# Layer-0 attention epilogue and output-projection hand-offs: ScalarE evacuation in parts, GpSimd head-output schedule, statistics semaphore granularity, TensorE clock-keeping matmuls

A Trainium2 kernel in raw Bass, reviewed for correctness before it was run.

## The reference

~~~python
import numpy as np
import jax
import jax.numpy as jnp
def _softmax(x, axis=-1):
    return jax.nn.softmax(x, axis=axis)
def _gelu(x):
    return jax.nn.gelu(x, approximate=True)
def _silu(x):
    return jax.nn.silu(x)
def _sigmoid(x):
    return jax.nn.sigmoid(x)
def _layernorm(x, axis=-1, eps=1e-5):
    m = jnp.mean(x, axis=axis, keepdims=True)
    v = jnp.var(x, axis=axis, keepdims=True)
    return (x - m) / jnp.sqrt(v + eps)
def _scatter_add(tgt, idx, src, axis=0):
    return tgt.at[idx].add(src)
def _segment_sum(src, seg, n):
    return jax.ops.segment_sum(src, seg, n)
kernel_name = 'mk_conv_seq_d2_conv_nchw512_367a32'
def setup_inputs(seed: int = 0):
    np.random.seed(seed)
    _w = jnp.asarray
    def _rec_inputs():
        import jax
        import jax.numpy as jnp
        _gk = jax.random.key(seed)
        x = -0.0002928 + 1 * jax.random.normal(jax.random.fold_in(_gk, 1), (8, 512, 32, 32), jnp.float32)
        return x
    x = _rec_inputs()
    def _L0_conv_setup():
        import jax, jax.numpy as jnp
        import numpy as np
        NHEAD = 8
        GROUPS = 32
        EPS = 1e-05
        def group_norm(x, scale, bias):
            b, c, h, w = x.shape
            xg = x.reshape(b, GROUPS, c // GROUPS, h, w)
            mu = xg.mean(axis=(2, 3, 4), keepdims=True)
            var = xg.var(axis=(2, 3, 4), keepdims=True)
            xg = (xg - mu) * jax.lax.rsqrt(var + EPS)
            return xg.reshape(b, c, h, w) * scale[None, :, None, None] + bias[None, :, None, None]
        key = jax.random.key(seed)
        ks = jax.random.split(key, 3)
        B, C, H, W = (8, 512, 32, 32)
        s = 0.02
        return {'x': jax.random.normal(ks[0], (B, C, H, W), jnp.float32), 'gn1_scale': jnp.ones((C,), jnp.float32), 'gn1_bias': jnp.zeros((C,), jnp.float32), 'w_qkv': jax.random.normal(ks[1], (3 * C, C), jnp.float32) * s, 'b_qkv': jnp.zeros((3 * C,), jnp.float32), 'w_proj': jax.random.normal(ks[2], (C, C), jnp.float32) * s, 'b_proj': jnp.zeros((C,), jnp.float32), 'gn2_scale': jnp.ones((C,), jnp.float32), 'gn2_bias': jnp.zeros((C,), jnp.float32)}
    _L0_conv_all = _L0_conv_setup()
    _L0_conv_in = {k: v for k, v in _L0_conv_all.items() if k in ('gn1_scale', 'gn1_bias', 'w_qkv', 'b_qkv', 'w_proj', 'b_proj', 'gn2_scale', 'gn2_bias', )}
    del _L0_conv_all
    def _L1_conv_setup():
        import jax, jax.numpy as jnp
        import numpy as np
        def _weight_norm(v, g):
            return g[:, None] * v / jnp.linalg.norm(v, axis=1, keepdims=True)
        key = jax.random.key(seed)
        k0, k1, k2 = jax.random.split(key, 3)
        B, C, H, W = (4, 512, 64, 64)
        x = jax.random.normal(k0, (B, C, H, W), dtype=jnp.float32)
        v_qkv = jax.random.normal(k1, (3 * C, C), dtype=jnp.float32) * 0.02
        g_qkv = jnp.ones((3 * C,), dtype=jnp.float32)
        v_out = jax.random.normal(k2, (C, C), dtype=jnp.float32) * 0.02
        g_out = jnp.ones((C,), dtype=jnp.float32)
        return {'x': x, 'v_qkv': v_qkv, 'g_qkv': g_qkv, 'v_out': v_out, 'g_out': g_out}
    _L1_conv_all = _L1_conv_setup()
    _L1_conv_in = {k: v for k, v in _L1_conv_all.items() if k in ('v_qkv', 'g_qkv', 'v_out', 'g_out', )}
    del _L1_conv_all
    return {
        "x": x,
        "L0_conv_gn1_scale": _L0_conv_in["gn1_scale"],
        "L0_conv_gn1_bias": _L0_conv_in["gn1_bias"],
        "L0_conv_w_qkv": _L0_conv_in["w_qkv"],
        "L0_conv_b_qkv": _L0_conv_in["b_qkv"],
        "L0_conv_w_proj": _L0_conv_in["w_proj"],
        "L0_conv_b_proj": _L0_conv_in["b_proj"],
        "L0_conv_gn2_scale": _L0_conv_in["gn2_scale"],
        "L0_conv_gn2_bias": _L0_conv_in["gn2_bias"],
        "L1_conv_v_qkv": _L1_conv_in["v_qkv"],
        "L1_conv_g_qkv": _L1_conv_in["g_qkv"],
        "L1_conv_v_out": _L1_conv_in["v_out"],
        "L1_conv_g_out": _L1_conv_in["g_out"],
    }
def reference(x, L0_conv_gn1_scale, L0_conv_gn1_bias, L0_conv_w_qkv, L0_conv_b_qkv, L0_conv_w_proj, L0_conv_b_proj, L0_conv_gn2_scale, L0_conv_gn2_bias, L1_conv_v_qkv, L1_conv_g_qkv, L1_conv_v_out, L1_conv_g_out):
    import jax
    import jax.numpy as jnp
    def _L0_conv_ref(x, gn1_scale, gn1_bias, w_qkv, b_qkv, w_proj, b_proj, gn2_scale, gn2_bias):
        import jax, jax.numpy as jnp
        import numpy as np
        NHEAD = 8
        GROUPS = 32
        EPS = 1e-05
        def group_norm(x, scale, bias):
            b, c, h, w = x.shape
            xg = x.reshape(b, GROUPS, c // GROUPS, h, w)
            mu = xg.mean(axis=(2, 3, 4), keepdims=True)
            var = xg.var(axis=(2, 3, 4), keepdims=True)
            xg = (xg - mu) * jax.lax.rsqrt(var + EPS)
            return xg.reshape(b, c, h, w) * scale[None, :, None, None] + bias[None, :, None, None]
        b, c, h, w = x.shape
        n = h * w
        ch = c // NHEAD
        hn = group_norm(x, gn1_scale, gn1_bias)
        qkv = jnp.einsum('bchw,oc->bohw', hn, w_qkv) + b_qkv[None, :, None, None]
        qkv = qkv.reshape(b * NHEAD, 3 * ch, n)
        q, k, v = jnp.split(qkv, 3, axis=1)
        scale = ch ** (-0.25)
        wgt = jnp.einsum('bct,bcs->bts', q * scale, k * scale)
        wgt = jax.nn.softmax(wgt, axis=-1)
        a = jnp.einsum('bts,bcs->bct', wgt, v).reshape(b, c, h, w)
        out = jnp.einsum('bchw,oc->bohw', a, w_proj) + b_proj[None, :, None, None]
        out = group_norm(out, gn2_scale, gn2_bias)
        return x + out
    def _L1_conv_ref(x, v_qkv, g_qkv, v_out, g_out):
        import jax, jax.numpy as jnp
        import numpy as np
        def _weight_norm(v, g):
            return g[:, None] * v / jnp.linalg.norm(v, axis=1, keepdims=True)
        B, C, H, W = x.shape
        w_qkv = _weight_norm(v_qkv, g_qkv)
        w_out = _weight_norm(v_out, g_out)
        xt = x.reshape(B, C, H * W)
        qkv = jnp.einsum('oc,bcn->bon', w_qkv, xt)
        rms = jnp.sqrt(jnp.mean(jnp.square(qkv), axis=1, keepdims=True)) + 0.0001
        qkv = qkv / rms
        q, k, v = jnp.split(qkv, 3, axis=1)
        scores = jnp.einsum('bci,bcj->bij', q, k) * C ** (-0.5)
        attn = jax.nn.softmax(scores, axis=-1)
        h = jnp.einsum('bij,bcj->bci', attn, v)
        h = jnp.einsum('oc,bcn->bon', w_out, h).reshape(B, C, H, W)
        return (x + h) * 2.0 ** (-0.5)
    def _gn(v, G=32, eps=1e-5):
        B_, C_, H_, W_ = v.shape
        g = v.reshape(B_, G, C_ // G, H_, W_)
        m = jnp.mean(g, axis=(2, 3, 4), keepdims=True)
        s = jnp.var(g, axis=(2, 3, 4), keepdims=True)
        return ((g - m) / jnp.sqrt(s + eps)).reshape(v.shape)
    def _ln_c(v, eps=1e-6):
        m = jnp.mean(v, axis=1, keepdims=True)
        s = jnp.var(v, axis=1, keepdims=True)
        return (v - m) / jnp.sqrt(s + eps)
    def _ln_t(v, eps=1e-5):
        m = jnp.mean(v, axis=-1, keepdims=True)
        s = jnp.var(v, axis=-1, keepdims=True)
        return (v - m) / jnp.sqrt(s + eps)
    def _to_tokens(v):
        B_, C_, H_, W_ = v.shape
        return v.reshape(B_, C_, H_ * W_).transpose(0, 2, 1)
    def _from_tokens(t, like):
        B_, C_, H_, W_ = like.shape
        return t.transpose(0, 2, 1).reshape(B_, C_, H_, W_)
    x = _L0_conv_ref(x, L0_conv_gn1_scale, L0_conv_gn1_bias, L0_conv_w_qkv, L0_conv_b_qkv, L0_conv_w_proj, L0_conv_b_proj, L0_conv_gn2_scale, L0_conv_gn2_bias)
    x = _L1_conv_ref(x, L1_conv_v_qkv, L1_conv_g_qkv, L1_conv_v_out, L1_conv_g_out)
    return x
_drawn_inputs = setup_inputs
def setup_inputs(seed=0):
    import zlib
    import numpy as np
    out = dict(_drawn_inputs(seed))
    spreads = {'L0_conv_gn1_scale': (1.0, 0.6),
     'L0_conv_gn1_bias': (0.0, 0.1),
     'L0_conv_b_qkv': (0.0, 0.1),
     'L0_conv_b_proj': (0.0, 0.1),
     'L0_conv_gn2_scale': (1.0, 0.2),
     'L0_conv_gn2_bias': (0.0, 0.1),
     'L1_conv_g_qkv': (1.0, 0.2),
     'L1_conv_g_out': (1.0, 0.2)}
    factors = {}
    for name, (base, spread) in spreads.items():
        noise = np.random.default_rng([zlib.crc32(name.encode()), seed]).standard_normal(out[name].shape)
        drawn = base * np.exp(spread * noise) if base else spread * noise
        out[name] = jnp.asarray(drawn.astype(out[name].dtype))
    for name, factor in factors.items():
        out[name] = (out[name] * factor).astype(out[name].dtype)
    return out
~~~

## The kernel before

This version passed the check below.

Parts that the change does not touch are left out, as marked.

~~~python
import concourse.bass as bass
from concourse import mybir
from contextlib import ExitStack
B, C, N = 8, 512, 1024
HEADS = 8
CH = C // HEADS
P = 128
KB = C // P
NT = N // P
HALF = 512
PAIRS = HEADS // 2
UNITS0 = HEADS * 2
UNITS = UNITS0 + 2
STEPS0 = 4 * UNITS0
GN_EPS = 1e-5
RMS_EPS = 1e-4
RES = 2.0 ** -0.5
f32 = mybir.dt.float32
f32r = mybir.dt.float32r
ACT = mybir.ActivationFunctionType
ALU = mybir.AluOpType
AX = mybir.AxisListType
QK_STEPS = (5, 7, 9, 11)
def qk_part(step):
    if step % 16 in QK_STEPS and step < STEPS0 - 16:
        return 4 * (step // 16 + 1) + QK_STEPS.index(step % 16)
    return None
# ... lines 28 to 31 left out
A_STEPS = (47, 49, 51, 53, 57, 60)
BIG = [("qk", j) for j in range(4)] + [("v", i) for i in range(3)]
for _step in range(STEPS0):
    if qk_part(_step) is not None:
        BIG.append(("qk", qk_part(_step)))
    BIG.append(("s", _step))
BIG += [("proj", k) for k in range(KB)] + [("gna", 0), ("gnb", 0)] + [("g", k) for k in range(KB)]
BIG += [("y", 0), ("y", 1), ("y", 2), ("y", 3), ("u", 0), ("u", 1), ("u", 2), ("r", 0)]
BIG += [("u", s) for s in range(3, NT)] + [("s1", t) for t in range(5)]
BIG += [("gna", 1), ("s1", 5), ("gnb", 1), ("s1", 6), ("s1", 7)]
NBIG = len(BIG)
assert NBIG % 2 == 0
HI = [key for key in BIG if key[0] in ("v", "qk", "y", "u")]
BIG_LAST = [key for key in BIG if key not in (("gna", 1), ("gnb", 1))]
SETUP_BIG = 3 * KB
BIG_BASE = SETUP_BIG
DVE_LINKS = 16
SCALE0 = float(CH) ** -0.5
SCALE1 = float(C) ** -0.5
XC_PARTS = [(0, slice(0, HALF)), (0, slice(HALF, N))] + [(k, slice(0, N)) for k in range(1, KB)]
LAG = 5
KEEP_CLOCK = 20
CREDIT = 1
def build(nc, x, wv_t, wp_t, wqk_t, v_qkv, v_out, wo_t, vecs, consts, out):
    ctx = ExitStack()
    with ctx:
        def sb(name, shape, dt=f32):
            return ctx.enter_context(nc.sbuf_tensor(name, shape, dt))
        def ps(name, cols):
            return ctx.enter_context(nc.psum_tensor(name, [P, cols], f32))
        def sem(name):
            return ctx.enter_context(nc.semaphore(name))
        d_wv = nc.dram_tensor("d_wv", [P, 4096], f32)
        d_wp = nc.dram_tensor("d_wp", [P, 4096], f32)
        d_qk = nc.dram_tensor("d_qk", [PAIRS, P, 2048], f32)
        d_g = nc.dram_tensor("d_g", [P, 4096], f32)
        d_m = nc.dram_tensor("d_m", [P, 4096], f32)
        d_u = nc.dram_tensor("d_u", [P, 4096], f32)
        X = sb("X", [P, KB, N])
        XA = sb("XA", [P, KB, N])
        HH = sb("HH", [P, KB, N], f32r)
        HL = sb("HL", [P, KB, N], f32r)
        VT = sb("VT", [P, NT, N], f32r)
        ST = sb("ST", [P, 10, N], f32r)
        PB = sb("PB", [P, 8, N])
        PT = sb("PT", [P, 4, 2, HALF], f32r)
        W = [sb("W0", [P, 4096], f32r), sb("W1", [P, 4096], f32r)]
        RB = sb("RB", [P, N])
# ... lines 80 to 83 left out
        small = sb("small", [P, 208])
        stats = small[:, 0:48].rearrange("p (k s) -> p k s", k=KB)
        mv = small[:, 48:56].rearrange("p (k s) -> p k s", k=KB)
        gmean, dev, cmean = small[:, 56:60], small[:, 60:64], small[:, 64:68]
# ... lines 88 to 93 left out
        expo = small[:, 192:208]
        bq, bk, bv = vec[:, 0:4], vec[:, 4:8], vec[:, 8:12]
        gs1, gb1, gs2, gb2, bp = (vec[:, 12 + 4 * i:16 + 4 * i] for i in range(5))
        g_l1 = vec[:, 32:48]
# ... lines 98 to 109 left out
        def stack(kind, head):
            return ST[:, {"q": 0, "kh": 2, "kl": 4}[kind] + head, :]
        def unstacked(kind, part):
            return ST[:, 6 + 2 * kind + part, :]
        w_full = [w[:, :].rearrange("p (h k n) -> p h k n", h=2, k=KB) for w in W]
# ... lines 115 to 201 left out
        def w1_block(j, start=0, stop=HALF):
            return PB[:, j // 2, HALF * (j % 2) + start:HALF * (j % 2) + stop]
        def qk_part_of(tile, part):
            return tile.rearrange("p (k n) -> p k n", k=KB)[:, :, P * part:P * part + P]
        def wqk_stage(i):
# ... lines 207 to 228 left out
        def _(sp):
# ... lines 230 to 236 left out
            for j in range(8):
                sp.dma_start(w1_block(j), v_qkv[j]).then_inc(s_in_l1, 16)
            sp.dma_start(XA[:, 0:2, :].rearrange("p a n -> p (a n)"), v_out).then_inc(s_in_vout, 16)
            sp.dma_start(X[:, 0:2, :].rearrange("p a n -> p (a n)"), wv_t).then_inc(s_in_l0, 16)
            sp.dma_start(X[:, 2:4, :].rearrange("p a n -> p (a n)"), wp_t).then_inc(s_in_l0, 16)
# ... lines 242 to 246 left out
            sp.wait_ge(s_split_lo, 6)
            sp.dma_start(XA[:], src_x(0)).then_inc(s_x_next, 16)
            def store_qk(i, done):
                sp.dma_start(d_qk[i], VT[:, 2 * i:2 * i + 2, :].rearrange("p a n -> p (a n)").bitcast(f32)).then_inc(done, 16)
            store_qk(0, s_stored_first)
            sp.dma_start(d_wp[:], W[1][:].bitcast(f32)).then_inc(s_stored_first, 16)
# ... lines 253 to 280 left out
            def body(b, last):
                sp.wait_ge(s_o_full, b * 24 + CREDIT)
                own_wait(sp)
                sp.dma_start(w_qk(1).rearrange("p h k n -> p (h k n)").bitcast(f32), d_qk[1]).then_inc(ld_qk[1], 16)
                stack_head(b, 0, 0)
                stack_head(b, 0, 1)
                sp.wait_ge(s_out_done, (b * 8 + CREDIT) * 16)
                own_wait(sp)
                sp.dma_start(X[:], src_x(b)).then_inc(s_x_res, 16)
# ... lines 290 to 300 left out
                stack_head(b, 3, 1)
                sp.wait_ge(s_big_full, big_count(b, ("proj", KB - 1)))
                own_wait(sp)
                sp.dma_start(W[1][:].bitcast(f32), d_m[:]).then_inc(s_ld_m, 16)
                if not last:
                    sp.wait_ge(s_xc_ready, (b + 1) * len(XC_PARTS))
                    sp.wait_ge(s_xc_hi, (b + 1) * len(XC_PARTS))
                    own_wait(sp)
                    sp.dma_start(XA[:], src_x(b + 1)).then_inc(s_x_next, 16)
                sp.wait_ge(s_big_full, big_count(b, ("g", KB - 1)))
                own_wait(sp)
# ... lines 312 to 320 left out
                for j in range(8):
                    sp.wait_ge(s_y_out, b * 8 + j + 1 + CREDIT)
                    own_wait(sp)
                    c, e = j // 4, j % 4
                    sp.dma_start(out[b].rearrange("(k p) n -> p k n", p=P)[:, e, HALF * c:HALF * c + HALF],
                                 X[:, e, HALF * c:HALF * c + HALF]).then_inc(s_out_done, 16)
            each_batch(sp, body)
            sp.wait_ge(s_out_done, (B * 8 + CREDIT) * 16)
        @block.tensor
        def _(pe):
            mm = nc.tensor.matmul
            def split_product(dst, stat, mov, ks):
# ... lines 333 to 337 left out
                return last
            def group_means(n, tile, bias, done):
                pe.wait_ge(s_gn_mean, n)
                last = mm(tile[:, 0:KB], gavg[:], mv[:, :, 0], start=True, stop=bias is None)
                if bias is not None:
                    last = mm(tile[:, 0:KB], gavg[:], bias, start=False, stop=True)
                last.then_inc(done, 1)
            def group_vars(n, tile, done):
                mm(tile[:, 0:KB], gavg[:], mv[:, :, 1], start=True, stop=False)
                pe.wait_ge(s_gn_var, n)
                mm(tile[:, 0:KB], gavg[:], dev, start=False, stop=True).then_inc(done, 1)
            pe.sem_inc(s_o_full, CREDIT)
            pe.wait_ge(s_in_wo, 16)
# ... lines 351 to 378 left out
            def body(b, last_batch):
                def released(key):
                    i = big_at(b, key)
                    if i >= 2:
                        kind, k = (BIG_LAST if last_batch else BIG)[i - 2]
                        reader, per = {"v": (s_v_ready, 5), "qk": (s_nat_ready, 16), "s": (s_exp_done, 72),
                                       "proj": (s_pr_ready, 4), "gna": (s_gn_var, 2), "gnb": (s_gn_veps, 2),
                                       "g": (s_prod_ready, 4), "r": (s_r_ready, 1),
                                       "y": (s_y_ready, 4), "u": (s_vp_ready, 8), "s1": (s_s1_ready, 8)}[kind]
                        pe.wait_ge(reader, b * per + k + (2 if kind in ("gna", "gnb") else 1))
                    return big[i % 2]
                pe.wait_ge(s_hn_ready, b * KB + KB)
# ... lines 391 to 397 left out
                def project_last_v(s):
                    if s == NT - 2:
                        pe.wait_ge(s_y_out, b * 8 + CREDIT)
                    split_product(ops[s % 2][:], lambda h, k: (HH, HL)[h][:, k, P * s:P * s + P],
                                  lambda h, k: w_full[0][:, h, k, :], range(KB)).then_inc(s_v_full, 1)
# ... lines 403 to 410 left out
                def transposes(u, s):
                    n = 8 * u + s
                    if s == 0:
                        pe.wait_ge(s_p_norm, b * 72 + 4 * u + 4)
                    if n >= 2:
                        pe.wait_ge(s_pt_ready, b * 144 + n - 1)
# ... lines 417 to 420 left out
                def values0(n):
                    u, s = n // 8, n % 8
                    if s == 0:
                        if u == 0:
                            pe.wait_ge(s_v_ready, b * 5 + 5)
                        elif u > 1:
                            pe.wait_ge(s_corr_done, b * 16 + u - 1)
                    pe.wait_ge(s_pt_ready, b * 144 + n + 1)
                    for part in range(2):
                        last = mm(ops[u % 2][:], VT[:, s, P * (u // 2):P * (u // 2) + P], pt_slot(u, s)[:, part, :],
                                  start=(s == 0 and part == 0), stop=(s == 7 and part == 1))
                    if s == 7:
                        last.then_inc(s_o_full, 1)
                def scores0(u, tb):
                    head = u // 2 % 2
# ... lines 436 to 450 left out
                for step in range(STEPS0 + LAG):
# ... lines 452 to 461 left out
                    if n > 0:
                        values0(n - 2)
                        values0(n - 1)
                values0(8 * UNITS0 - 2)
                values0(8 * UNITS0 - 1)
                pe.wait_ge(s_ld_wp, b * 16 + 16)
                pe.wait_ge(s_a_hi, b * 8 + 6)
                pe.wait_ge(s_a_lo, b * 6 + 6)
                def project_out(t, o, pairs):
                    for half in range(2):
                        if o == 0 and pairs == [PAIRS - 1]:
                            pe.wait_ge(s_a_hi, b * 8 + 7 + half)
                            pe.wait_ge(s_a_lo_last, b * 2 + 1 + half)
                        cols = slice(HALF * half, HALF * half + HALF)
                        for k in pairs:
                            for i, (wp, ap) in enumerate(((0, 0), (0, 1), (1, 0))):
                                last = mm(t[:, cols], w_full[1][:, wp, k, P * o:P * o + P], (HH, HL)[ap][:, k, cols],
                                          start=(k == 0 and i == 0), stop=(k == PAIRS - 1 and i == 2))
                        if half == 0 and pairs[-1] == PAIRS - 1:
                            last.then_inc(s_proj_half, 1)
                    return last
                tiles = [released(("proj", o)) for o in range(2)]
                for o in range(2):
                    project_out(tiles[o], o, range(PAIRS - 1))
                for o in range(2):
                    project_out(tiles[o], o, [PAIRS - 1]).then_inc(s_big_full, 1)
                for o in (2, 3):
                    project_out(released(("proj", o)), o, range(PAIRS)).then_inc(s_big_full, 1)
                group_means(2 * b + 2, released(("gna", 0)), bp, s_big_full)
                group_vars(2 * b + 2, released(("gnb", 0)), s_big_full)
                pe.wait_ge(s_corr_done, b * 16 + 16)
                for _ in range(KEEP_CLOCK):
                    mm(ops[1][:], VT[:, 0, 0:P], VT[:, 0, 0:HALF], start=True, stop=True)
                def from_x1(kind, k, slot, blocks=range(KB)):
                    t = released((kind, k))
                    for half in range(2):
                        if kind == "g" and (k or half):
                            pe.wait_ge(s_xc_lo, b * len(XC_PARTS) + k + 2)
                        elif kind == "g":
                            pe.wait_ge(s_xc_lo, b * len(XC_PARTS) + 1)
                        cols = slice(HALF * half, HALF * half + HALF)
                        last = split_product(t[:, cols], lambda h, j: w_full[slot][:, h, j, P * k:P * k + P],
                                             lambda h, j: (HH, HL)[h][:, j, cols], blocks)
                    last.then_inc(s_big_full, 1)
                def project_vp(s):
                    t = released(("u", s))
                    split_product(t[:, 0:HALF], lambda h, k: (HH, HL)[h][:, k, P * s:P * s + P],
                                  lambda h, k: w_full[0][:, h, k, :], range(KB)).then_inc(s_big_full, 1)
                pe.wait_ge(s_ld_g, b * 16 + 16)
                for k in range(KB):
                    from_x1("g", k, 0, range(k + 1))
                pe.wait_ge(s_ld_m, b * 16 + 16)
                from_x1("y", 0, 1)
                from_x1("y", 1, 1)
                t = ops[0]
                pe.wait_ge(s_a_done, b * 16 + 16)
                pe.wait_ge(s_prod_sum, b + 1)
                for s in range(NT):
                    last = mm(t[:, s:s + 1], PB[:, 4, P * s:P * s + P], ones[:, 0:1], start=True, stop=True)
                last.then_inc(s_sum_full, 1)
                from_x1("y", 2, 1)
# ... lines 523 to 527 left out
                pe.wait_ge(s_diag_ready, b + 1)
                for half in range(2):
                    cols = slice(HALF * half, HALF * half + HALF)
                    last = mm(t[:, cols], ones[:], PB[:, 0, cols], start=True, stop=True)
                last.then_inc(s_big_full, 1)
                for s in range(3, NT):
# ... lines 534 to 541 left out
                def values1(c, e, s):
                    use = 4 * c + e
                    if s == 0:
                        if use >= 2:
                            pe.wait_ge(s_y_out, b * 8 + use - 1 + CREDIT)
                    if e < 2:
                        pe.wait_ge(s_pt_ready, b * 144 + 8 * (UNITS0 + c) + s + 1)
                    ptb = pt_slot(UNITS0 + c, s)
                    for i, (vp, pp) in enumerate(((0, 0), (0, 1), (1, 0))):
# ... lines 551 to 553 left out
                    if s == 7:
                        last.then_inc(s_o_full, 1)
                pe.wait_ge(s_y_ready, b * 4 + 4)
                for i in range(4):
# ... lines 558 to 581 left out
        def _(act):
            act_fn = nc.scalar.activation
            def square_sums(n, src, col):
                if n > 1:
                    act.wait_ge(s_square_sum, n - 1)
                act_fn(RB[:, 0:HALF], src, ACT.Square, accum_out=ssq[:, col:col + 1]).then_inc(s_square_sum, 1)
            def product_hi(i):
                act.wait_ge(s_big_full, i + 1)
                if i == 2 * KB:
                    act.wait_ge(s_const_set, 1)
                for cols, factor in product_parts(i):
                    at = HALF * (i % KB)
                    last = act_fn(product_stage(i // KB)[:, at + cols.start:at + cols.stop], big[i % 2][:, cols],
                                  ACT.Copy, scale=factor)
                last.then_inc(s_prod_hi, 1)
            act.wait_ge(s_in_l1v, 4 * 16)
            for j in range(4):
                square_sums(j + 1, w1_block(8 + j), 8 + j)
            act.wait_ge(s_in_l1, 8 * 16)
            for j in range(8):
                square_sums(j + 5, w1_block(j), j)
                if j == 4:
                    product_hi(0)
            product_hi(1)
            act.wait_ge(s_in_vout, 16)
            for j in range(4):
                square_sums(j + 13, XA[:, j // 2, HALF * (j % 2):HALF * (j % 2 + 1)], 12 + j)
            product_hi(2)
            product_hi(3)
            act.wait_ge(s_in_l0, 32)
            for w, src in ((W[0], X[:, 0:2, :]), (W[1], X[:, 2:4, :])):
                act_fn(w[:, 0:2048], src.rearrange("p a n -> p (a n)"), ACT.Copy).then_inc(s_split_hi, 1)
            act.wait_ge(s_in_qk, 16 * PAIRS)
            for i in range(PAIRS):
                if i % 2 == 0:
# ... lines 617 to 625 left out
            def norm_hi(n):
                for k in range(KB):
                    act.wait_ge(s_hn_f, n * 4 + k + 1)
                    act_fn(HH[:, k, :], XA[:, k, :], ACT.Copy).then_inc(s_hn_hi, 1)
            norm_hi(0)
            product_hi(2 * KB + 2)
            product_hi(2 * KB + 3)
            def body(b, last_batch):
                def full(key):
                    act.wait_ge(s_big_full, big_count(b, key))
                    return big[big_at(b, key) % 2]
                def v_hi(i):
                    t = full(("v", i))
                    act_fn(v_heads(2 * i, 2 * i + 2)[:, :, 0:4:3, :], t[:, :].rearrange("p (q x d) -> p q x d", x=2, d=CH), ACT.Copy)\
                        .then_inc(s_big_hi, 1)
                def last_v_hi(s):
                    act.wait_ge(s_v_full, b * 2 + s - 5)
                    act_fn(v_heads(s, s + 1)[:, :, 0:4:3, :], ops[s % 2][:].rearrange("p (q x d) -> p q x d", x=2, d=CH),
                           ACT.Copy).then_inc(s_v_hi, 1)
                def qk_hi(j):
                    t = full(("qk", j))
                    pair, what, half = j // 4, j % 4 // 2, j % 2
                    if pair:
                        act.wait_ge(s_stack_a, (b * PAIRS + pair) * 96)
                        act.wait_ge(s_stack_b, (b * PAIRS + pair) * 96)
                    act_fn(unstacked(what, 0)[:, HALF * half:HALF * half + HALF], t[:, 0:HALF], ACT.Identity,
                           bias=(bq, bk)[what][:, pair:pair + 1])\
                        .then_inc(s_big_hi, 1)
                def exps(u, tb):
                    t = full(("s", 4 * u + tb))
                    act.wait_ge(s_row_max, b * 64 + 4 * u + tb + 1)
                    i = 4 * (u % 2) + tb
                    act_fn(PB[:, i, :], t[:], ACT.Exp, bias=negmax[:, i:i + 1], accum_out=rowsum[:, i:i + 1])\
                        .then_inc(s_exp_done, 1)
                def pt_hi(u, s):
                    n = 8 * u + s
                    act.wait_ge(s_t_full, b * 144 + n + 1)
                    act_fn(pt_slot(u, s)[:, 0, :], tps[n % 2][:], ACT.Copy).then_inc(s_pt_hi, 1)
                def corr(u):
                    act.wait_ge(s_o_full, b * 24 + u + 1 + CREDIT)
                    if u:
                        act.wait_ge(s_a_done, b * 16 + u)
                    lo, to = ((64, 0), (0, 64))[u // 2 % 2]
                    act_fn(RB[to:to + 64, 0:HALF], ops[u % 2][lo:lo + 64, :], ACT.Copy)
                    act_fn(RB[to:to + 64, HALF:N], ops[u % 2][to:to + 64, :], ACT.Identity,
                           bias=bv[to:to + 64, u // 4:u // 4 + 1]).then_inc(s_corr_done, 1)
                def a_hi(pair, half):
                    act.wait_ge(s_a_done, b * 16 + 4 * pair + half + 3)
                    cols = slice(HALF * half, HALF * half + HALF)
                    act_fn(HH[:, pair, cols], XA[:, pair, cols], ACT.Copy).then_inc(s_a_hi, 1)
                for j in range(4):
                    qk_hi(j)
                for i in range(3):
                    v_hi(i)
                for step in range(STEPS0 + LAG):
                    u, tb, n = step // 4, step % 4, 2 * (step - LAG)
                    if qk_part(step) is not None:
                        qk_hi(qk_part(step))
                    if n >= 0:
                        pt_hi(n // 8, n % 8)
                        pt_hi(n // 8, n % 8 + 1)
                    if tb == 2 and u >= 2:
                        corr(u - 2)
                    if step < STEPS0:
                        exps(u, tb)
                    if last_values(step):
                        last_v_hi(last_values(step))
                    for part in a_parts(step):
                        a_hi(*part)
                a_hi(3, 0)
                corr(UNITS0 - 1)
                a_hi(3, 1)
                for o in range(KB):
                    t = full(("proj", o))
                    if o == 0:
                        act.wait_ge(s_a_lo, b * 6 + 6)
                        act.wait_ge(s_a_lo_last, b * 2 + 2)
                    act.wait_ge(s_pr_stats, b * 4 + o + 1)
                    act_fn(XA[:, o, :], t[:], ACT.Identity, bias=bp[:, o:o + 1]).then_inc(s_pr_ready, 1)
                for i, (k, cols) in enumerate(XC_PARTS):
                    act.wait_ge(s_res_sum, b * len(XC_PARTS) + i + 1)
                    if i == 0:
                        act.wait_ge(s_coef_b, b + 1)
                    act_fn(HH[:, k, cols], XA[:, k, cols], ACT.Identity, bias=coefB[:, k:k + 1], scale=RES)\
                        .then_inc(s_xc_hi, 1)
                for k in range(KB):
                    t = full(("y", k))
                    act_fn(ST[:, k, :], t[:], ACT.Copy).then_inc(s_big_hi, 1)
                act.wait_ge(s_diag_ready, b + 1)
                for s in range(NT):
                    t = full(("u", s))
                    act_fn(VT[:, s, 0:HALF], t[:, 0:HALF], ACT.Copy, scale=rcol[:, s:s + 1])\
                        .then_inc(s_big_hi, 1)
                def exps1(i):
                    act.wait_ge(s_neg_ready, b * 8 + i + 1)
                    act_fn(PB[:, i, :], PB[:, i, :], ACT.Exp, bias=negmax[:, i:i + 1], scale=rcol[:, i:i + 1],
                           accum_out=rowsum[:, i:i + 1]).then_inc(s_exp_done, 1)
                for i in range(4):
                    exps1(i)
                for c in range(2):
                    for tb in range(4):
                        pt_hi(UNITS0 + c, 2 * tb)
                        pt_hi(UNITS0 + c, 2 * tb + 1)
                        if c == 0:
                            exps1(4 + tb)
                    if c == 0 and not last_batch:
                        norm_hi(b + 1)
            each_batch(act, body)
        @block.gpsimd
        def _(pool):
            nc.gpsimd.memset(expo[:, 0:8], 0.5)
            nc.gpsimd.memset(expo[:, 8:16], -0.5).then_inc(s_expo_set, 1)
            pool.wait_ge(s_expo_set, 1)
            for n, rows in ((4, slice(8, 12)), (12, slice(0, 8)), (16, slice(12, 16))):
                pool.wait_ge(s_square_sum, n)
                nc.gpsimd.tensor_tensor(rnorm[:, rows], ssq[:, rows], expo[:, 8:8 + rows.stop - rows.start], ALU.pow)\
                  .then_inc(s_norm_pow, 1)
                if n == 4:
                    nc.gpsimd.memset(ones[:], 1.0)
                    nc.gpsimd.memset(product_stage(2).bitcast(f32), 0.0).then_inc(s_const_set, 1)
            def group_rstd(n):
                pool.wait_ge(s_gn_veps, n)
                nc.gpsimd.tensor_tensor(rstd, veps, expo[:, 8:12], ALU.pow).then_inc(s_gn_rstd, 1)
            group_rstd(1)
            def body(b, last_batch):
                def normalise(n):
                    i = n % 8
                    pool.wait_ge(s_recip_done, b * 72 + n + 1)
                    own_wait(pool)
                    nc.gpsimd.tensor_scalar(PB[:, i, :], PB[:, i, :], rinv[:, i:i + 1], 1.0, ALU.mult, ALU.mult)\
                      .then_inc(s_p_norm, 1)
                def head_out(u):
                    pool.wait_ge(s_corr_done, b * 16 + u + 1)
                    pool.wait_ge(s_p_norm, b * 72 + min(4 * u + 10, 4 * UNITS0))
                    if u == UNITS0 - 2:
                        pool.wait_ge(s_a_lo, b * 6 + 6)
                    rows, pair, c = slice(64 * (u // 2 % 2), 64 * (u // 2 % 2) + 64), u // 4, u % 2
                    nc.gpsimd.tensor_tensor(XA[rows, pair, HALF * c:HALF * c + HALF], RB[rows, 0:HALF],
                                            RB[rows, HALF:N], ALU.add).then_inc(s_a_done, 1)
                    pool.wait_ge(s_a_done, b * 16 + u + 1)
                    own_wait(pool)
                def a_lo(pair, half):
                    pool.wait_ge(s_a_hi, b * 8 + 2 * pair + half + 1)
                    cols = slice(HALF * half, HALF * half + HALF)
                    nc.gpsimd.tensor_tensor(HL[:, pair, cols], XA[:, pair, cols], HH[:, pair, cols].bitcast(f32),
                                            ALU.subtract).then_inc(s_a_lo, 1)
                for n in range(4 * UNITS0):
                    normalise(n)
                    if n % 4 == 1 and n >= 8:
                        head_out(n // 4 - 2)
                    for part in a_parts(n):
                        a_lo(*part)
                head_out(UNITS0 - 2)
                head_out(UNITS0 - 1)
                group_rstd(2 * b + 2)
                pool.wait_ge(s_coef_b, b + 1)
                for i, (k, cols) in enumerate(XC_PARTS):
                    pool.wait_ge(s_res_sum, b * len(XC_PARTS) + i + 1)
                    own_wait(pool)
                    nc.gpsimd.tensor_scalar(X[:, k, cols], XA[:, k, cols], RES, coefB[:, k:k + 1], ALU.mult, ALU.add)\
                      .then_inc(s_xc_ready, 1)
                pool.wait_ge(s_ms_done, b + 1)
                nc.gpsimd.tensor_tensor(rms, mean_sq, expo[:, 0:8], ALU.pow).then_inc(s_rms_done, 1)
                for i in range(8):
                    if i == 4:
                        normalise(64 + 3)
                    pool.wait_ge(s_s1_ready, b * 8 + i + 1)
                    own_wait(pool)
                    nc.gpsimd.tensor_scalar(negmax[:, i:i + 1], rowmax1[:, i:i + 1], rcol[:, i:i + 1], -1.0,
                                            ALU.mult, ALU.mult).then_inc(s_neg_ready, 1)
                    if i == 6 and not last_batch:
                        group_rstd(2 * b + 3)
                    if i and i != 4:
                        normalise(64 + i - 1)
                normalise(71)
            each_batch(pool, body)
        @block.vector
        def _(dve):
            V = nc.vector
            links = [0, 0]
            def link(instruction):
                instruction.then_inc(s_dve_step, 1)
                links[1] += 1
                dve.wait_ge(s_dve_step, links[0] + links[1])
            dve.sem_inc(s_y_out, CREDIT)
            dve.wait_ge(s_in_vec, 48)
            V.tensor_scalar(bq, bq, SCALE0, None, ALU.mult)
# ... lines 813 to 854 left out
            def channel_stats(k):
# ... lines 856 to 858 left out
                return V.bn_aggr(mv[:, k, :], stats[:, k, :])
            def group_dev(tile, mean):
                link(V.tensor_tensor(dev, mean, tile[:, 0:KB], ALU.subtract))
                V.tensor_copy(gmean, tile[:, 0:KB])
                V.tensor_tensor(dev, dev, dev, ALU.mult).then_inc(s_gn_var, 1)
            def group_veps(tile):
                V.tensor_scalar(veps, tile[:, 0:KB], GN_EPS, None, ALU.add).then_inc(s_gn_veps, 1)
            def group_coef_a(n, scale):
                dve.wait_ge(s_gn_rstd, n)
                link(V.tensor_tensor(coefA, rstd, scale, ALU.mult))
            def group_coef_b(bias, times):
                link(V.scalar_tensor_tensor(coefT, gmean, times, coefA, ALU.mult, ALU.mult))
                return V.tensor_tensor(coefB, bias, coefT, ALU.subtract)
# ... lines 872 to 898 left out
            def body(b, last_batch):
                links[0], links[1] = links_before + b * DVE_LINKS, 0
                def at(key):
                    return big_count(b, key)
                def tile(key):
                    return big[big_at(b, key) % 2]
                def v_lo(i):
# ... lines 906 to 914 left out
                def qk_lo(j):
                    pair, what, half = j // 4, j % 4 // 2, j % 2
                    dve.wait_ge(s_big_hi, hi_count(b, ("qk", j)))
                    cols = slice(HALF * half, HALF * half + HALF)
                    V.scalar_tensor_tensor(unstacked(what, 1)[:, cols], tile(("qk", j))[:, 0:HALF],
                                           (bq, bk)[what][:, pair:pair + 1],
                                           unstacked(what, 0)[:, cols].bitcast(f32), ALU.add, ALU.subtract)\
                     .then_inc(s_nat_ready, 1)
                def row_max(u, tb):
                    i = 4 * (u % 2) + tb
                    dve.wait_ge(s_big_full, at(("s", 4 * u + tb)))
                    V.tensor_reduce(negmax[:, i:i + 1], tile(("s", 4 * u + tb))[:], axis=AX.X, op=ALU.max,
                                    negate=True).then_inc(s_row_max, 1)
                def recip(u, tb):
                    i = 4 * (u % 2) + tb
# ... lines 930 to 939 left out
                    v_lo(i)
                for step in range(STEPS0 + LAG):
                    u, tb, n = step // 4, step % 4, 2 * (step - LAG)
                    if qk_part(step) is not None:
                        qk_lo(qk_part(step))
                    if step < STEPS0:
                        row_max(u, tb)
                    if last_values(step - 1):
                        last_v_lo(last_values(step - 1))
                    if 1 <= step <= STEPS0:
                        recip((step - 1) // 4, (step - 1) % 4)
                    if n >= 0:
                        pt_lo(n // 8, n % 8)
                        pt_lo(n // 8, n % 8 + 1)
                for half in range(2):
                    dve.wait_ge(s_a_hi, b * 8 + 7 + half)
                    cols = slice(HALF * half, HALF * half + HALF)
                    V.tensor_tensor(HL[:, 3, cols], XA[:, 3, cols], HH[:, 3, cols].bitcast(f32), ALU.subtract)\
                     .then_inc(s_a_lo_last, 1)
                for k in range(KB):
                    dve.wait_ge(s_proj_half, b * 4 + k + 1)
                    V.bn_stats(stats[:, k, 0:6], tile(("proj", k))[:, 0:HALF])
                    dve.wait_ge(s_big_full, at(("proj", k)))
                    V.bn_stats(stats[:, k, 6:12], tile(("proj", k))[:, HALF:N]).then_inc(s_pr_stats, 1)
                    dve.wait_ge(s_pr_stats, b * 4 + k + 1)
                    own_wait(dve)
                    last = V.bn_aggr(mv[:, k, :], stats[:, k, :])
                last.then_inc(s_gn_mean, 1)
                dve.wait_ge(s_gn_mean, 2 * b + 2)
                link(V.tensor_tensor(cmean, mv[:, :, 0], bp, ALU.add))
                dve.wait_ge(s_big_full, at(("gna", 0)))
                group_dev(tile(("gna", 0)), cmean)
                dve.wait_ge(s_big_full, at(("gnb", 0)))
                group_veps(tile(("gnb", 0)))
                group_coef_a(2 * b + 2, gs2)
                group_coef_b(gb2, RES).then_inc(s_coef_b, 1)
                dve.wait_ge(s_x_res, b * 16 + 16)
                for i, (k, cols) in enumerate(XC_PARTS):
                    V.scalar_tensor_tensor(XA[:, k, cols], XA[:, k, cols], coefA[:, k:k + 1], X[:, k, cols],
                                           ALU.mult, ALU.add).then_inc(s_res_sum, 1)
                    if i >= 2:
                        xc_lo(b, i - 2)
                xc_lo(b, len(XC_PARTS) - 2)
                xc_lo(b, len(XC_PARTS) - 1)
                for k in range(KB):
                    dve.wait_ge(s_big_full, at(("g", k)))
                    V.tensor_tensor(PB[:, 4 + k, :], tile(("g", k))[:], X[:, k, :], ALU.mult)\
                     .then_inc(s_prod_ready, 1)
                    if k:
# ... lines 989 to 996 left out
                def y_lo(k):
                    dve.wait_ge(s_big_hi, hi_count(b, ("y", k)))
                    V.tensor_tensor(ST[:, 4 + k, :], tile(("y", k))[:], ST[:, k, :].bitcast(f32), ALU.subtract)\
                     .then_inc(s_y_ready, 1)
                def vp_lo(s):
                    dve.wait_ge(s_big_hi, hi_count(b, ("u", s)))
                    V.scalar_tensor_tensor(VT[:, s, HALF:N], tile(("u", s))[:, 0:HALF], rcol[:, s:s + 1],
                                           VT[:, s, 0:HALF].bitcast(f32), ALU.mult, ALU.subtract)\
                     .then_inc(s_vp_ready, 1)
                y_lo(0)
# ... lines 1007 to 1020 left out
                dve.wait_ge(s_big_full, at(("r", 0)))
                V.tensor_copy(RB[:], tile(("r", 0))[:]).then_inc(s_r_ready, 1)
                for s in range(3, NT):
                    vp_lo(s)
# ... lines 1025 to 1035 left out
                def layer_out(j):
                    c, e = j // 4, j % 4
                    dve.wait_ge(s_o_full, b * 24 + UNITS0 + j + 1 + CREDIT)
                    xs = X[:, e, HALF * c:HALF * c + HALF]
                    V.scalar_tensor_tensor(xs, ops[j % 2][:], wscale[:, 12 + e:13 + e], xs, ALU.mult, ALU.add)\
# ... lines 1041 to 1090 left out
NEG = -3.0e38
def kernel(**inputs):
# ... lines 1093 to 1120 left out
    aps = [nc.dram_tensor(k, v.shape, f32, kind="ExternalInput").ap() for k, v in arrays.items()]
    out = nc.dram_tensor("out", (B, C, N), f32, kind="ExternalOutput").ap()
# ... lines 1123 to 1126 left out
~~~

## The change

The change smooths the ScalarE stream in layer 0. The two copies that drain an attention output from PSUM are issued two steps apart instead of back to back, and the GpSimd addition that consumes them moves two normalisations later. The projection evacuation is cut into halves, so ScalarE can start on the first bank while VectorE still takes statistics on the second. The matmuls that only kept the TensorE clock warm, and the wait in front of them, are dropped.

~~~diff
--- before.py
+++ after.py
@@ -49,9 +49,8 @@
 SCALE0 = float(CH) ** -0.5
 SCALE1 = float(C) ** -0.5
 XC_PARTS = [(0, slice(0, HALF)), (0, slice(HALF, N))] + [(k, slice(0, N)) for k in range(1, KB)]
 LAG = 5
-KEEP_CLOCK = 20
 CREDIT = 1
 def build(nc, x, wv_t, wp_t, wqk_t, v_qkv, v_out, wo_t, vecs, consts, out):
     ctx = ExitStack()
     with ctx:
@@ -488,11 +487,8 @@
                 for o in (2, 3):
                     project_out(released(("proj", o)), o, range(PAIRS)).then_inc(s_big_full, 1)
                 group_means(2 * b + 2, released(("gna", 0)), bp, s_big_full)
                 group_vars(2 * b + 2, released(("gnb", 0)), s_big_full)
-                pe.wait_ge(s_corr_done, b * 16 + 16)
-                for _ in range(KEEP_CLOCK):
-                    mm(ops[1][:], VT[:, 0, 0:P], VT[:, 0, 0:HALF], start=True, stop=True)
                 def from_x1(kind, k, slot, blocks=range(KB)):
                     t = released((kind, k))
                     for half in range(2):
                         if kind == "g" and (k or half):
@@ -660,16 +656,19 @@
                 def pt_hi(u, s):
                     n = 8 * u + s
                     act.wait_ge(s_t_full, b * 144 + n + 1)
                     act_fn(pt_slot(u, s)[:, 0, :], tps[n % 2][:], ACT.Copy).then_inc(s_pt_hi, 1)
-                def corr(u):
-                    act.wait_ge(s_o_full, b * 24 + u + 1 + CREDIT)
-                    if u:
-                        act.wait_ge(s_a_done, b * 16 + u)
+                def corr(u, part):
+                    if part == 0:
+                        act.wait_ge(s_o_full, b * 24 + u + 1 + CREDIT)
+                        if u:
+                            act.wait_ge(s_a_done, b * 16 + u)
                     lo, to = ((64, 0), (0, 64))[u // 2 % 2]
-                    act_fn(RB[to:to + 64, 0:HALF], ops[u % 2][lo:lo + 64, :], ACT.Copy)
-                    act_fn(RB[to:to + 64, HALF:N], ops[u % 2][to:to + 64, :], ACT.Identity,
-                           bias=bv[to:to + 64, u // 4:u // 4 + 1]).then_inc(s_corr_done, 1)
+                    if part == 0:
+                        act_fn(RB[to:to + 64, 0:HALF], ops[u % 2][lo:lo + 64, :], ACT.Copy)
+                    else:
+                        act_fn(RB[to:to + 64, HALF:N], ops[u % 2][to:to + 64, :], ACT.Identity,
+                               bias=bv[to:to + 64, u // 4:u // 4 + 1]).then_inc(s_corr_done, 1)
                 def a_hi(pair, half):
                     act.wait_ge(s_a_done, b * 16 + 4 * pair + half + 3)
                     cols = slice(HALF * half, HALF * half + HALF)
                     act_fn(HH[:, pair, cols], XA[:, pair, cols], ACT.Copy).then_inc(s_a_hi, 1)
@@ -684,25 +683,31 @@
                     if n >= 0:
                         pt_hi(n // 8, n % 8)
                         pt_hi(n // 8, n % 8 + 1)
                     if tb == 2 and u >= 2:
-                        corr(u - 2)
+                        corr(u - 2, 0)
+                    if tb == 0 and u >= 3:
+                        corr(u - 3, 1)
                     if step < STEPS0:
                         exps(u, tb)
                     if last_values(step):
                         last_v_hi(last_values(step))
                     for part in a_parts(step):
                         a_hi(*part)
                 a_hi(3, 0)
-                corr(UNITS0 - 1)
+                corr(UNITS0 - 1, 0)
+                corr(UNITS0 - 1, 1)
                 a_hi(3, 1)
                 for o in range(KB):
                     t = full(("proj", o))
                     if o == 0:
                         act.wait_ge(s_a_lo, b * 6 + 6)
                         act.wait_ge(s_a_lo_last, b * 2 + 2)
-                    act.wait_ge(s_pr_stats, b * 4 + o + 1)
-                    act_fn(XA[:, o, :], t[:], ACT.Identity, bias=bp[:, o:o + 1]).then_inc(s_pr_ready, 1)
+                    for half in range(2):
+                        act.wait_ge(s_pr_stats, b * 8 + 2 * o + half + 1)
+                        cols = slice(HALF * half, HALF * half + HALF)
+                        last = act_fn(XA[:, o, cols], t[:, cols], ACT.Identity, bias=bp[:, o:o + 1])
+                    last.then_inc(s_pr_ready, 1)
                 for i, (k, cols) in enumerate(XC_PARTS):
                     act.wait_ge(s_res_sum, b * len(XC_PARTS) + i + 1)
                     if i == 0:
                         act.wait_ge(s_coef_b, b + 1)
@@ -755,9 +760,9 @@
                     nc.gpsimd.tensor_scalar(PB[:, i, :], PB[:, i, :], rinv[:, i:i + 1], 1.0, ALU.mult, ALU.mult)\
                       .then_inc(s_p_norm, 1)
                 def head_out(u):
                     pool.wait_ge(s_corr_done, b * 16 + u + 1)
-                    pool.wait_ge(s_p_norm, b * 72 + min(4 * u + 10, 4 * UNITS0))
+                    pool.wait_ge(s_p_norm, b * 72 + min(4 * u + 12, 4 * UNITS0))
                     if u == UNITS0 - 2:
                         pool.wait_ge(s_a_lo, b * 6 + 6)
                     rows, pair, c = slice(64 * (u // 2 % 2), 64 * (u // 2 % 2) + 64), u // 4, u % 2
                     nc.gpsimd.tensor_tensor(XA[rows, pair, HALF * c:HALF * c + HALF], RB[rows, 0:HALF],
@@ -770,9 +775,9 @@
                     nc.gpsimd.tensor_tensor(HL[:, pair, cols], XA[:, pair, cols], HH[:, pair, cols].bitcast(f32),
                                             ALU.subtract).then_inc(s_a_lo, 1)
                 for n in range(4 * UNITS0):
                     normalise(n)
-                    if n % 4 == 1 and n >= 8:
+                    if n % 4 == 3 and n >= 8:
                         head_out(n // 4 - 2)
                     for part in a_parts(n):
                         a_lo(*part)
                 head_out(UNITS0 - 2)
@@ -957,12 +962,12 @@
                     V.tensor_tensor(HL[:, 3, cols], XA[:, 3, cols], HH[:, 3, cols].bitcast(f32), ALU.subtract)\
                      .then_inc(s_a_lo_last, 1)
                 for k in range(KB):
                     dve.wait_ge(s_proj_half, b * 4 + k + 1)
-                    V.bn_stats(stats[:, k, 0:6], tile(("proj", k))[:, 0:HALF])
+                    V.bn_stats(stats[:, k, 0:6], tile(("proj", k))[:, 0:HALF]).then_inc(s_pr_stats, 1)
                     dve.wait_ge(s_big_full, at(("proj", k)))
                     V.bn_stats(stats[:, k, 6:12], tile(("proj", k))[:, HALF:N]).then_inc(s_pr_stats, 1)
-                    dve.wait_ge(s_pr_stats, b * 4 + k + 1)
+                    dve.wait_ge(s_pr_stats, b * 8 + 2 * k + 2)
                     own_wait(dve)
                     last = V.bn_aggr(mv[:, k, :], stats[:, k, :])
                 last.then_inc(s_gn_mean, 1)
                 dve.wait_ge(s_gn_mean, 2 * b + 2)
~~~

## The check

The check is the build for the chip, then a run in the instruction-level simulator with its race detector on. The run must end, and the outputs must be finite and agree with the reference within bounds. The ways it can end:

A. it passes
B. a data race: two accesses to the same memory (SBUF, PSUM or DRAM) that nothing orders, a PSUM bank conflict among them
C. a semaphore race: a wait that different increments can meet, or an increment or clear that is not ordered with a wait and can change what the wait sees
D. deadlock or hang: instructions wait on each other for ever, whether the build finds the cycle, the simulator stops, or the run times out
E. NaN or inf turns up in an output or on the way
F. wrong values: finite, but they differ from the reference by more than the check allows
G. a read of memory that was never written or still holds another tile's data, or an access out of bounds
H. the build refuses the kernel: no space, an operand or instruction that the hardware rules do not allow, or a check of the builder such as low-precision accumulation
I. the chip stops the program with an error

## The review, before the run

**Removed TensorE wait (`ops` reuse).** This place deserves the least trust, because `pe.wait_ge(s_corr_done, b * 16 + 16)` disappears.
- The next visible TensorE write to an `ops` bank is the column sum into `ops[0]`, behind `pe.wait_ge(s_a_done, b * 16 + 16)`.
- The 16th `s_a_done` comes from `head_out(15)`, which itself waits `s_corr_done >= b*16+16`. Both `ops` banks are therefore drained by then.
- `values1` use 1 writes `ops[1]` later in the same stream, so it is covered too.
- The `g` and `y` products use `big`, guarded by `released`. No later matmul needs the dropped results, since the visible `ops` accumulations open with their own start.

**`corr` in two parts.**
- Part 0 runs at step 4u+10 and part 1 at step 4u+12. The loop covers steps 0 to 68.
- Part 0 covers u = 0..14 (last at step 66). Part 1 covers u = 0..14 (last at step 68, where `u` is 17 and `tb` is 0). Both parts of 15 follow the loop.
- This gives sixteen `s_corr_done` increments per batch, as before. Part 0 of u+1 (step 4u+14) never passes part 1 of u.

**`RB` and the `ops` read.**
- Part 0 waits for `s_o_full` and for `s_a_done >= b*16+u`, so `head_out(u-1)` has finished reading `RB`. Part 1 follows on the same in-order engine.
- The increment on part 1 covers part 0, as the old pair of instructions already assumed.
- TensorE reuses `ops[u%2]` in `values0` of unit u+2, which waits for u+1 completions. Meanwhile it writes only the other bank.

**Deadlock.**
- `values0(8(u+2))` is at TensorE step 4u+14 and needs ScalarE step 4u+12. That step needs transposes 8u+14 and 8u+15 from TensorE step 4u+12. Two steps of slack remain.
- `head_out(u)` now follows `normalise(4u+11)` and waits for ScalarE step 4u+12. The next demand on GpSimd is `s_p_norm` 4u+16, at TensorE step 4u+17.
- `corr(u+1, 0)` at step 4u+14 needs `head_out(u)`. That needs `recip(4u+11)`, in VectorE step 4u+12, so there is no cycle.
- `a_hi(2, 1)` at step 60 needs `head_out(11)`, which follows `normalise(55)` and ScalarE step 56. `a_hi(2, 0)` at 57 needs `head_out(10)`, which follows `normalise(51)` and step 52.
- After the loop, `a_hi(3, 0)` needs `head_out(14)`, which needs part 1 of 14 at step 68. That is issued earlier.

**GpSimd counts.** `n % 4 == 3 and n >= 8` gives n = 11..63, hence u = 0..13, with 14 and 15 after the loop. The self-wait `min(4 * u + 12, 4 * UNITS0)` equals the normalisations already issued: 12 at n = 11, and 64 at n = 63 and for the last two. At n = 47 and 51, `head_out` closes with its own wait before `a_lo`.

**`s_pr_stats`.**
- VectorE now increments twice per projection block, eight per batch.
- ScalarE waits `b*8+2*o+half+1`. VectorE waits `b*8+2*k+2` before `bn_aggr`. Both are exact, and the visible increments all come from one engine, in order.
- No other visible wait uses this semaphore. A use in the omitted lines would be the remaining risk, and the old zero base argues against one in setup.

**PSUM in the projection.** A `big` tile is 1024 fp32 columns, two 2 KiB banks. ScalarE reads columns 0:512 while VectorE may read 512:1024, which is a different bank. The Trainium skill's PSUM page makes the bank within a quadrant the unit of collision. `full(("proj", o))` shows that TensorE has finished both halves.

**`XA` in the projection.** The `s_a_lo` and `s_a_lo_last` waits at `o == 0` precede both halves. `s_pr_ready` sits on the second half, so tile release and the path through `gnb` to the residual sum still cover both writes.

**Numerics, shapes, initialisation.** The same operations run on the same elements. The halves tile 0:1024 exactly and no new buffer appears. `KEEP_CLOCK` has no other visible use.

Chances: A 91%, B 3%, C 1%, D 2%, E 0.5%, F 1%, G 0.5%, H 1%, I 0%.

Forecast: A.

## The result

The version passed the check.

## Which parts matter

Each of these was run through the same check:

- the change without its part at lines 774 to 964 (from `if n % 4 == 1 and n >= 8:`) of the kernel before: deadlocked ("DeadlockException: Deadlock detected! / simulate(): machine quiescent with 8 timeline(s) still parked — deadlock: /   core 0 I-1062: parked on SemWait { wait: SyncWait { sync_type: semaphore, id: 144, ant_name: Some("p_norm"), wait_mode: sem_ge_reg, wait_value: None, wait_reg: Some("PE_tmp_1053") }, receive_overhead_ns: 12 }")

## Why

The version passed. One run with a part left out shows a dependence between its pieces; the rest is read from the code.

**GpSimd head output.** Two edits go with the `corr` split: `head_out` moved to `if n % 4 == 3 and n >= 8:`, and its self-wait raised to `min(4 * u + 12, 4 * UNITS0)`. The raised wait needs the move. At n = 4u+11 GpSimd has issued normalise(0) to normalise(4u+11), exactly 4u+12 increments of `s_p_norm`. The wait has no margin: at n = 11 it asks for 12 of 12.

The run without the part from line 774 kept the wait of 4u+12 but put `head_out` back at n = 4u+9. In GpSimd's order, normalise(0) to normalise(9) come first, then the waits of `head_out(0)`, then normalise(10). That wait asks for 12 when ten have been issued, and the two missing increments stand behind it on the same engine.

On TensorE, the wait at the head of `transposes(2, 0)` asks `s_p_norm` for 12 in batch 0. TensorE therefore waits for normalisations that GpSimd cannot reach. The printed message agrees: `ant_name: Some("p_norm")` with `wait_reg: Some("PE_tmp_1053")`. It names only one of 8 parked timelines, so GpSimd's own stop is worked out from the code.

**Statistics semaphore.** The same left-out part held the VectorE side of `s_pr_stats`, so that run also had one increment per block against ScalarE's `b * 8 + 2 * o + half + 1`. On that fault alone, ScalarE's second half of block 1 would want 4. VectorE gives the fourth only after projection 3, whose tile needs `s_pr_ready` 2, which ScalarE raises after block 1. TensorE would then stop on `s_pr_ready`, not on `p_norm`, so the message points to the GpSimd fault, which comes earlier in batch 0. The semaphore fault alone was not run.

In the version as changed, both `bn_stats` increment, which makes eight per batch. VectorE's own wait `b * 8 + 2 * k + 2` matches. Had ScalarE kept `b * 4 + o + 1`, its wait for block 1 would be met by block 0's two increments, and ScalarE could read a bank while VectorE still reads it (not run).

**Projection halves.** ScalarE reads columns 0:512 only after the first `bn_stats`, and 512:1024 only after the second. Each half is one 2 KiB bank, so ScalarE on the first and VectorE on the second use different banks. `full(("proj", o))` has already closed both halves for TensorE. `s_pr_ready` sits on the second half, so the tile is not given back early.

**`corr` in two parts.** For units 0 to 14, part 0 of unit u is at ScalarE step 4u+10 and part 1 at 4u+12; both parts of unit 15 follow the loop. The only visible increment of `s_corr_done` is on part 1, so `head_out` and TensorE's `values0` of unit u+2 wait for both reads of `ops[u % 2]`. Sixteen increments per batch remain. An increment on part 0 instead would let GpSimd read `RB[:, HALF:N]` before it is written (not run).

**Removed TensorE wait.** The next visible write to an `ops` bank is the column sum in `ops[0]`, behind `pe.wait_ge(s_a_done, b * 16 + 16)`. The sixteenth `s_a_done` follows the sixteenth `s_corr_done`, so both banks are drained. The matmuls that went with the wait gave nothing that visible code reads.

**Not settled.** No run isolates the `corr` split, the dropped matmuls or the projection halves. Whether the self-wait needs 4u+12 rather than the old 4u+10 at the new place is not shown either.

## On a chip

The pass does not show speed: the Trainium skill's page "TensorE: Matmul & The Clock Gate" says that the array falls back to half clock after about 3.4 µs of idleness, so dropping the clock-keeping matmuls may slow the products that follow without changing their values. The hand-off of a projection tile between VectorE and ScalarE also depends on the two halves being separate PSUM banks on silicon; the Trainium skill's "PSUM — Partial Sum Buffer" supports that with its 2 KiB bank, and the code with its 512-column halves.

## The review in hindsight

The forecast was right. The deciding step was the count under GpSimd: "The self-wait `min(4 * u + 12, 4 * UNITS0)` equals the normalisations already issued: 12 at n = 11". The run with the schedule put back to n = 4u+9 stopped on that same semaphore, as the count implies.

The `s_pr_stats` step was also sound: it checked both ends, eight increments per batch against waits of `b*8+2*o+half+1` and `b*8+2*k+2`.

The review gave least trust to the removed TensorE wait. It closed that place with the `s_a_done` chain, and nothing in the result speaks against the reasoning. A place with no margin was the GpSimd self-wait: the review found the equality there but did not say that an earlier call would stop the engine on itself. That is a matter of ranking, not a wrong step.

## What to carry to other kernels

When an engine waits on a semaphore that its own later instructions raise, count the increments issued before the wait in code order; if the threshold exceeds that count and no other engine raises the semaphore, the engine stops on itself, as after a call moved two trips earlier here, and the message may name another engine waiting behind it. When a schedule position and a wait value change together, treat them as one edit and check the exact number at the first and last trip. When an increment is split in two, recount every wait on that semaphore on every engine.
